# A change to a kernel

A Trainium2 kernel in raw Bass. Each change is traced through the code before it is run; then its result is given, and at the end why.

## The inputs

The reference program's inputs, by name, type and shape:

~~~text
x: float32 [2, 2048, 512]
ctx_1024: float32 [2, 77, 512]
g_xattn: float32 [1]
g_ffn: float32 [1]
L0_xattn_w_q: float32 [512, 512]
L0_xattn_w_k: float32 [512, 512]
L0_xattn_w_v: float32 [512, 512]
L0_xattn_w_o: float32 [512, 512]
L0_ffn_W_fc: float32 [2048, 512]
L0_ffn_ln_w: float32 [2048]
L0_ffn_ln_b: float32 [2048]
L0_ffn_W_proj: float32 [512, 2048]
~~~

## The kernel

This version passes the check below. Parts that the changes do not touch are left out, as marked.

~~~python
import concourse.bass as bass
from concourse import mybir
from contextlib import ExitStack
P = 128
B, T, D = 2, 2048, 512
S = 77
NH, HD = 16, 32
HF = 2048
DB = D // P
HB = HF // P
NP = T // P
HS = NH * S
NJ = -(-HS // P)
HPB = P // HD
VW = HD + 1
NCHUNK = 16
CW = 2 * HF * D // P // NCHUNK
GT = 4
NG = 2 * NP // GT
AHEAD = 3
LN_EPS = 1e-5
GAMMA_EPS = 1e-6
X_SCALE = 2.0 ** 11
W_SCALE = 2.0 ** 15
Q_SHIFT = 2.0 ** -20
P_SCALE = 2.0 ** 12
# ... lines 27 to 32 stand in the diff
    return min(P, HS - P * j)
SIDE = 6
LAST = 2 * SIDE
def head_at(t, r):
    return SIDE * (r // 2) + 2 * t + r % 2 if t < DB - 1 else LAST + r
def build(nc, x, ctx_t, wq_t, wk_t, wv_t, wo_t, w_ffn, lnw, lnb, gates, out):
    f32, f16, bf16 = mybir.dt.float32, mybir.dt.float16, mybir.dt.bfloat16
    ALU = mybir.AluOpType
    ACT = mybir.ActivationFunctionType
    AX = mybir.AxisListType
    ds = bass.ds
    x_v = x.rearrange("b (i p) d -> p i b d", p=P)
# ... lines 45 to 47 left out
    with keep:
        def sb(stack, name, shape, dt=f32):
            return stack.enter_context(nc.sbuf_tensor(name, shape, dt))
        def sem(name):
            return keep.enter_context(nc.semaphore(name))
# ... lines 53 to 56 left out
        ident = sb(keep, "ident", [P, P])
# ... lines 58 to 86 left out
        Z_BANKS = (6, 0)
        def norm_x(i, for_pool=False):
# ... lines 89 to 99 left out
            nc.vector.tensor_scalar(ve[:], mv[:, i % 2, :, 1], LN_EPS, X_SCALE ** -2, ALU.add, ALU.mult).then_inc(ve_ready, 1)
        def scale_x(i):
            nc.vector.wait_ge(rs_ready, i + 1)
            for s in range(2):
                nc.vector.tensor_scalar(xn[:, s, :], xs[:, ds(i, 1), s, :].rearrange("p a n -> p (a n)"),
                                        mv[:, i % 2, s, 0:1], rs[:, s:s + 1], ALU.subtract, ALU.mult).then_inc(xn_ready, 1)
        def norm_group(g, tiles=range(GT), rest=True):
# ... lines 107 to 117 left out
            nc.vector.tensor_scalar(g_ve[:], g_mv[:, :, 1], LN_EPS, X_SCALE ** -2, ALU.add, ALU.mult).then_inc(g_ve_ready, 1)
        def scale_group(g, tiles=range(GT)):
            nc.vector.wait_ge(g_rs_ready, g)
            for tt in tiles:
                nc.vector.tensor_scalar(g_xn[:, tt, :], xs_tiles[:, ds(GT * g + tt, 1), :].rearrange("p a n -> p (a n)"),
                                        g_mv[:, tt, 0:1], g_rs[:, tt:tt + 1], ALU.subtract, ALU.mult).then_inc(g_xn_ready, 1)
# ... lines 124 to 129 left out
        with att:
            wq = sb(att, "wq", [P, 2, DB, D], f16)
            wo = sb(att, "wo", [P, 2, DB, D], f16)
# ... lines 133 to 144 left out
            sc = sb(att, "sc", [P, 8])
            osc = sb(att, "osc", [P, 1])
            psum = keep.enter_context(nc.psum_tensor("psum", [P, 8 * 512], f32))
            sc_ps = psum[:, 0:3 * 512]
            T0, T1, T2, Q, O = (psum[:, 512 * n:512 * (n + 1)] for n in range(3, 8))
            x_in, xt_prod, xt_hi, xt_ready, q_prod, q_hi, q_ready, sc_prod, sc_upper = (sem("a_" + n) for n in (
                "x_in", "xt_product", "xt_hi", "xt_ready", "q_product", "q_hi", "q_ready", "scores_product", "scores_upper"))
            maxd, shifted, expd, abs_done, wo_hi, wo_lo = (sem("a_" + n) for n in ("maxima", "scores_shifted", "exp_done", "abs_done", "wo_hi", "wo_lo"))
            wf_in = [sem(f"a_wf_in{k}") for k in range(2)]
            ax_hi, ax_lo = sem("a_x_hi"), sem("a_x_lo")
            ax_turned = [sem("a_x_turned0"), sem("a_x_turned1")]
# ... lines 156 to 161 stand in the diff
                    last = nc.tensor.transpose(to[:, k * P:(k + 1) * P], xn[:, s, k * P:(k + 1) * P], ident[:])
                last.then_inc(xt_prod, 1)
            def project_q(i, half, par, to, turned=False, between=None):
                if turned:
                    for s in range(2):
                        nc.tensor.wait_ge(ax_turned[s], 16 * i - 16)
                else:
                    nc.tensor.wait_ge(xt_ready, 2 * i + 2)
                for t in range(2 * half, 2 * half + 2):
                    if t % 2 and between is not None:
                        between()
                    for n, (a, b) in enumerate(QKV_ORDER):
                        for k in range(DB):
                            last = nc.tensor.matmul(to[:, (t % 2) * 2 * P:(t % 2 + 1) * 2 * P],
# ... lines 176 to 178 left out
            def score_tile(q, s, t, k, to):
                rows, h0 = slice(2 * HD * k, 2 * HD * (k + 1)), head_at(t, 2 * k)
                c0 = 512 * k + 2 * t * S if t < DB - 1 else 1024 + 2 * k * S
                return [(to[:, c0:c0 + 2 * S], q[rows, a, t, s * P:(s + 1) * P], kd[rows, b, s, h0 * S:(h0 + 2) * S])
                        for a, b in QKV_ORDER]
            def scores(i, s, par, to):
                nc.tensor.wait_ge(q_ready, 2 * i + 2)
                upper, lower = ([score_tile(qs[par], s, t, k, to) for t in range(DB)] for k in range(2))
# ... lines 187 to 199 left out
            def x_low(i, s, bank_):
                nc.vector.wait_ge(xt_hi, 2 * i + s + 1)
                nc.vector.tensor_tensor(xts[i][:, 1, :, s * P:(s + 1) * P], bank_[:, :].rearrange("p (k n) -> p k n", k=DB),
                                        xts[i][:, 0, :, s * P:(s + 1) * P], ALU.subtract).then_inc(xt_ready, 1)
            def q_high(i, half, par, bank_):
                nc.scalar.wait_ge(q_prod, 2 * i + half + 1)
                nc.scalar.mul(qs[par][:, 0, 2 * half:2 * half + 2, :],
                              bank_[:, :].rearrange("p (t n) -> p t n", t=2), Q_SHIFT).then_inc(q_hi, 1)
            def q_low(i, half, par, bank_):
                nc.vector.wait_ge(q_hi, 2 * i + half + 1)
                nc.vector.scalar_tensor_tensor(qs[par][:, 1, 2 * half:2 * half + 2, :].rearrange("p t n -> p (t n)"),
# ... lines 211 to 216 stand in the diff
                nc.scalar.wait_ge(ax_turned[s], 16 * i - 32)
                again = isinstance(i, int) and i >= NP
                tile = xs[:, ds(i - NP if again else i, 1), s, :].rearrange("p a n -> p (a n)")
                full = nc.scalar.activation(xn[:, s, :], tile, ACT.Identity, bias=shift[:, s:s + 1], scale=rs[:, s:s + 1])
                if again:
                    full.then_inc(g_xn_ready, 1)
                nc.scalar.activation(axh[:, s, 0, :], tile, ACT.Identity, bias=shift[:, s:s + 1],
                                     scale=rs[:, s:s + 1]).then_inc(ax_hi, 1)
            def shift_scores(tile, s, banks=sc_ps):
                nc.vector.wait_ge(sc_prod, tile + 1)
                n = 2 * tile
# ... lines 228 to 240 left out
            def exp(n, s):
                nc.scalar.wait_ge(shifted, n + 1)
                nc.scalar.activation(pr[:, s, 0:HS], pr[:, s, 0:HS], ACT.Exp, scale=esc[:]).then_inc(expd, 1)
            tmp = ExitStack()
            with tmp:
# ... lines 246 to 257 left out
                X0_BANKS, Q0_BANKS, X1_BANKS = (T2, Q), (O, THIRD), (T2, Q)
                TOPS = ((0, 2, THIRD), (2, 3, T2), (3, 5, O))
# ... lines 260 to 265 left out
                (ident_made, spread_zero, spread_made, rows_prod, rows_read, kd_zero, vs_zero, vs_ones, max_qk, max_o, max_v,
                 k_prod, v_prod, qkseq, oseq, vseq, pseq, sc_qk, sc_v, sc_o,
# ... lines 268 to 280 left out
                with nc.Block() as block:
                    @block.sync
                    def _(sp):
# ... lines 284 to 293 left out
                        sp.dma_start(wo_r, wo_t.rearrange(blocks, p=P)).then_inc(s_wo, 16)
# ... lines 295 to 301 left out
                    def _(pool):
                        g = nc.gpsimd
                        g.memset(ident[:], 0.0)
# ... lines 305 to 309 left out
                        g.affine_select(out=ident[:], in_=ident[:], compare_op=ALU.not_equal, fill=1.0, base=0,
# ... lines 311 to 315 left out
                            pool.wait_ge(ve_ready, i + 1)
                            g.tensor_tensor(rs[:], ve[:], neg_half[:, 0:2], ALU.pow).then_inc(rs_ready, 1)
                        def kd_low(h):
                            pool.wait_ge(kd_hi, h + 1)
                            if h:
                                pool.wait_ge(kd_lo, h)
                            (hi, hi4), (lo, lo4), k = kd_grid(0, h), kd_grid(1, h), k_rows(h)
                            for b in range(2):
                                g.tensor_tensor(lo[:, b], k[:, b, 0:DB - 1], hi[:, b], ALU.subtract)
                            g.tensor_tensor(lo4, k[:, :, DB - 1], hi4, ALU.subtract).then_inc(kd_lo, 1)
                        rstd(0)
                        rstd(1)
# ... lines 328 to 333 stand in the diff
                        pe.wait_ge(s_cx, 16)
                        for k in range(DB):
                            pe.wait_ge(s_wk[k], 16)
                            for t in range(DB):
                                last = mm(k_ps[:, t, :], wk_r[:, k, t * P:(t + 1) * P], cx[:, k, :],
                                          start=(k == 0 and t % 2 == 0), stop=(k == DB - 1 and t % 2 == 1), skip_group_check=True)
                        last.then_inc(k_prod, 1)
                        pe.wait_ge(ident_made, 1)
                        def top_row(n, ready, count):
                            c0, c1, bank_ = TOPS[n]
                            pe.wait_ge(ready, count)
                            for c in range(c0, c1):
                                last = mm(bank_[0:1, P * (c - c0):P * (c - c0 + 1)], mx[:, c:c + 1], ident[:],
# ... lines 347 to 356 left out
                                          start=(k == 0), stop=(k == DB - 1))
                                if k == 0 and at is not None:
                                    at()
                            last.then_inc(v_prod, 1)
                        def rows(ns):
                            for n in ns:
                                part, b, half = ROWS[n]
                                if n >= len(ROW_BANKS):
                                    pe.wait_ge(rows_read, n - len(ROW_BANKS) + 1)
                                for j in range(NJH * half, NJH * (half + 1)):
                                    for slot in range(3):
                                        h = min(heads_of(j)[0] + slot, NH - 1)
# ... lines 369 to 376 stand in the diff
                        project_v(1)
                        pe.wait_ge(wq_split, DB)
                        project_q(0, 0, 0, Q0_BANKS[0], between=lambda: top_row(1, max_v, 1))
                        spread_top(1)
                        pe.wait_ge(q_ready, 1)
                        project_q(0, 1, 0, Q0_BANKS[1], between=lambda: top_row(2, max_o, 2))
                        pe.wait_ge(sc_v, 1)
                        transpose_x(1, 0, X1_BANKS[0])
                        transpose_x(1, 1, X1_BANKS[1])
                        pe.wait_ge(kd_lo, HPB)
                        scores(0, 0, 0, sc_ps)
                        project_q(1, 0, 1, Q)
                        pe.wait_ge(shifted, 1)
                        scores(0, 1, 0, sc_ps)
                        spread_top(2)
                        pe.wait_ge(spread_made, 1)
                        pe.wait_ge(vs_lo, 1)
                        rows(range(0, 3))
# ... lines 395 to 400 stand in the diff
                        x_high(0, 0, X0_BANKS[0])
                        x_high(0, 1, X0_BANKS[1])
                        act.wait_ge(sc_qk, 1)
                        for k in range(DB):
                            a.activation(wq[:, 0, k], wq_r[:, k], ACT.Copy, scale=sc[:, 0:1]).then_inc(wq_hi, 1)
                        a.activation(ks[:], k_ps, ACT.Copy, scale=sc[:, 1:2]).then_inc(k_scaled, 1)
                        act.wait_ge(k_scaled, 1)
                        act.wait_ge(kd_zero, 2)
                        for h in range(HPB):
                            hi, hi4 = kd_grid(0, h)
                            a.copy(hi, k_rows(h)[:, :, 0:DB - 1])
                            a.copy(hi4, k_rows(h)[:, :, DB - 1]).then_inc(kd_hi, 1)
# ... lines 413 to 416 left out
                        a.activation(wk_r, wo_r, ACT.Abs, accum_out=mx[:, 3:4]).then_inc(max_o, 1)
                        q_high(0, 0, 0, Q0_BANKS[0])
                        act.wait_ge(sc_v, 1)
                        act.wait_ge(vs_ones, 1)
                        a.activation(vs[0:S, 0, :, :, 0:HD], v_ps.rearrange("p b (h c) -> p b h c", c=HD), ACT.Copy,
                                     scale=sc[0:S, 2:3]).then_inc(vs_hi, 1)
                        q_high(0, 1, 0, Q0_BANKS[1])
                        x_high(1, 0, X1_BANKS[0])
                        x_high(1, 1, X1_BANKS[1])
                        act.wait_ge(wf_in[0], 16)
                        a.activation(wf[:, 2], wf[:, 2], ACT.Abs, accum_out=asum[:, 0:1]).then_inc(abs_done, 1)
# ... lines 428 to 437 stand in the diff
                    @block.vector
                    def _(dve):
                        v = nc.vector
                        def find_top(n):
                            c0, c1, bank_ = TOPS[n]
                            dve.wait_ge(mx_row, n + 1)
                            v.tensor_reduce(tops[0:1, c0:c1], bank_[0:1, 0:P * (c1 - c0)].rearrange("p (c k) -> p c k", k=P),
                                            AX.X, ALU.max).then_inc(top_found, 1)
                        def scale_of(n, seq):
                            c0, c1, bank_ = TOPS[n]
                            dve.wait_ge(top_spread, n + 1)
# ... lines 449 to 452 left out
                            return v.tensor_scalar(sc[:, c0:c1], inv[:, c0:c1], W_SCALE, None, ALU.mult)
# ... lines 454 to 460 left out
                        for j in range(NJ):
                            for slot in range(3):
                                r = S * (heads_of(j)[0] + slot) - P * j
                                r0, r1 = max(r, 0), min(r + S, P, HS - P * j)
                                if r1 > r0:
                                    last = v.tensor_copy(spread[:, slot, P * j + r0:P * j + r1], ident[:, r0 - r:r1 - r])
# ... lines 467 to 475 left out
                        x_low(0, 0, X0_BANKS[0])
                        x_low(0, 1, X0_BANKS[1])
# ... lines 478 to 481 left out
                        for k in range(DB):
                            dve.wait_ge(wq_hi, k + 1)
                            v.scalar_tensor_tensor(wq[:, 1, k], wq_r[:, k], sc[:, 0:1], wq[:, 0, k],
                                                   ALU.mult, ALU.subtract).then_inc(wq_split, 1)
# ... lines 486 to 488 left out
                        v.tensor_tensor(prod[:, 0:1], big[:, 0:1], big[:, 1:2], ALU.mult).then_inc(pseq, 1)
                        dve.wait_ge(pseq, 1)
                        v.tensor_scalar(esc[:], prod[:, 0:1], HD ** -0.5 / (X_SCALE * W_SCALE * Q_SHIFT * W_SCALE), None, ALU.mult)
# ... lines 492 to 495 left out
                        q_low(0, 0, 0, Q0_BANKS[0])
                        dve.wait_ge(vs_hi, 1)
                        for b in range(2):
                            last = v.scalar_tensor_tensor(vs[0:S, 1, b, :, 0:HD], v_ps[:, b, :].rearrange("p (h c) -> p h c", c=HD),
                                                          sc[0:S, 2:3], vs[0:S, 0, b, :, 0:HD], ALU.mult, ALU.subtract)
                        last.then_inc(vs_lo, 1)
                        q_low(0, 1, 0, Q0_BANKS[1])
                        x_low(1, 0, X1_BANKS[0])
                        x_low(1, 1, X1_BANKS[1])
                        shift_scores(0, 0)
                        find_top(2)
                        q_low(1, 0, 1, Q)
                        scale_of(2, oseq).then_inc(sc_o, 1)
# ... lines 509 to 511 left out
                        v.tensor_tensor(prod[:, 1:2], big[:, 3:4], big[:, 2:3], ALU.mult).then_inc(pseq, 1)
                        dve.wait_ge(pseq, 2)
                        dve.wait_ge(th_done, 1)
                        v.tensor_scalar(osc[:], prod[:, 1:2], th[:, 0:1], 1.0 / (W_SCALE * W_SCALE), ALU.mult, ALU.mult)
            run = ExitStack()
            NWC = 3
            with run:
# ... lines 519 to 522 left out
                wc = [sb(run, f"wc{k}", [P, CW]) for k in range(NWC)]
# ... lines 524 to 547 left out
                w_in = [sem(f"a_w_in{k}") for k in range(NWC)]
                with nc.Block() as block:
                    @block.sync
                    def _(sp):
# ... lines 552 to 556 left out
                            sp.dma_start(wf[:, 2 - c % 2], w_ffn[2 * c:2 * c + 2].rearrange("c p n -> p c n")).then_inc(wf_in[c % 2], 16)
                        def load_chunk(c):
                            if c >= NWC:
                                sp.wait_ge(w_done, c - NWC + 1)
                            sp.dma_start(wc[c % NWC][:], w_ffn[c:c + 1].rearrange("c p n -> p (c n)")).then_inc(w_in[c % NWC], 16)
                        def turn_x(i, s):
                            sp.wait_ge(ax_lo, 2 * (i - 2) + s + 1)
                            if i < NP:
                                sp.wait_ge(q_prod, 2 * i - 2)
                                to = xts[i % 2][:, :, :, s * P:(s + 1) * P]
                            else:
                                sp.wait_ge(q_prod, 2 * NP - 2)
# ... lines 569 to 576 stand in the diff
                            if n >= 2:
                                sp.wait_ge(o_prod, n - 1)
                            sp.dma_start_transpose(ot[:, s].rearrange("p a k n -> p (a k) n"),
                                                   oh[:, s].rearrange("p a n -> p (a n)")).then_inc(o_turned[s], 16)
                        for i in range(NP):
# ... lines 582 to 587 stand in the diff
                                sp.wait_ge(x_in, 16 * i + 48)
                                load_x(i + 5)
                            if i:
                                for c in range(sum(CHUNKS[0:i - 1]), sum(CHUNKS[0:i])):
# ... lines 592 to 600 stand in the diff
                        def rstd(i):
                            pool.wait_ge(aseq, 2 * i + 2)
                            pool.wait_ge(ax_hi, 2 * i - 4)
                            g.tensor_scalar(less_mean[:], mv[:, i % 2, :, 0], -1.0, None, ALU.mult)
                            g.tensor_scalar(ve[:], mv[:, i % 2, :, 1], LN_EPS, X_SCALE ** -2, ALU.add, ALU.mult).then_inc(ve_ready, 1)
                            pool.wait_ge(ve_ready, i + 1)
                            g.tensor_tensor(rs[:], ve[:], neg_half[:, 0:2], ALU.pow).then_inc(rs_ready, 1)
                            pool.wait_ge(rs_ready, i + 1)
                            g.tensor_tensor(shift[:], less_mean[:], rs[:], ALU.mult).then_inc(shift_ready, 1)
                        def x_low(i, s):
                            pool.wait_ge(ax_hi, 2 * i - 4 + s + 1)
                            g.tensor_tensor(axh[:, s, 1, :], xn[:, s, :], axh[:, s, 0, :], ALU.subtract).then_inc(ax_lo, 1)
# ... lines 613 to 622 left out
                        def weights_below(c):
                            w = c // 8
                            pool.wait_ge(w_in[c % NWC], 16 * (c // NWC) + 16)
# ... lines 626 to 629 left out
                            g.tensor_scalar(wb[:, c % 2], wc[c % NWC][:], thr[:, 1, w:w + 1], None, ALU.is_lt).then_inc(w_cmp, 1)
                        def weight_pieces():
                            g.tensor_scalar(wsc[:], lnw_s[:], inv[:, 4:5], G_SCALE, ALU.mult, ALU.mult).then_inc(fseq, 1)
                            pool.wait_ge(fseq, 1)
                            g.tensor_copy(parts[:, :, 0], wsc[:])
                            g.tensor_copy(parts[:, :, 3], lnb_s[:]).then_inc(fseq, 1)
                            pool.wait_ge(fseq, 2)
                            g.tensor_tensor(rest[:, 0, :], wsc[:], parts[:, :, 0], ALU.subtract)
                            g.tensor_tensor(rest[:, 1, :], lnb_s[:], parts[:, :, 3], ALU.subtract).then_inc(fseq, 1)
                            pool.wait_ge(fseq, 3)
                            g.tensor_copy(parts[:, :, 1], rest[:, 0, :])
                            g.tensor_copy(parts[:, :, 4], rest[:, 1, :]).then_inc(fseq, 1)
                            pool.wait_ge(fseq, 4)
                            g.tensor_tensor(parts[:, :, 2], rest[:, 0, :], parts[:, :, 1], ALU.subtract)
                            g.tensor_tensor(parts[:, :, 5], rest[:, 1, :], parts[:, :, 4], ALU.subtract).then_inc(pieces, 1)
                        for i in range(NP):
                            for s in range(2):
# ... lines 647 to 655 stand in the diff
                                    weights_below(c)
                        weight_pieces()
                        for n in range(NL - 3, NL - 1):
                            add_branch(n)
                        group_rstd(1)
                    @block.tensor
                    def _(pe):
                        mm = nc.tensor.matmul
                        def transpose_p(n, s):
                            pe.wait_ge(expd, n + 1)
                            for c, (j0, j1) in enumerate(PT_BLOCKS):
                                if c == 1 and not (isinstance(n, int) and n == 0):
                                    pe.wait_ge(normed, n)
                                for j in range(j0, j1):
                                    last = nc.tensor.transpose(P_BANKS[c][:, (j - j0) * P:(j - j0 + 1) * P],
                                                               pr[:, s, P * j:P * (j + 1)], ident[:])
                                last.then_inc(pt_prod, 1)
                        def weigh_v(n, s):
                            first = [True, True]
                            for j in range(NJ):
# ... lines 676 to 680 left out
                                for ha, hb, side in parts:
                                    for m, (a, b) in enumerate(QKV_ORDER):
                                        final = m == 2 and (hb == 7 and j == 4 or j == NJ - 1)
                                        last = mm(V_BANKS[side][:, (ha % 8) * VW:(hb % 8 + 1) * VW],
                                                  pt[:, s, a, P * j:P * (j + 1)],
                                                  vd[:, b, s, j, (ha - h0) * VW:(hb - h0 + 1) * VW],
                                                  start=first[side], stop=final, skip_group_check=True)
                                        first[side] = False
                            last.then_inc(pv_prod, 1)
                        def transpose_o(n, s, to):
                            pe.wait_ge(normed, n + 1)
                            if to is O:
                                pe.wait_ge(x_done, n)
# ... lines 694 to 700 stand in the diff
                                pe.wait_ge(o_turned[s], 16 * pair + 16)
# ... lines 702 to 708 stand in the diff
                            if 2 in products:
                                last.then_inc(o_prod, 1)
                        def first_up(h):
                            for s in range(2):
                                pe.wait_ge(ax_turned[s], 16 * NP)
                            pe.wait_ge(w_done, NCHUNK // 2)
                            to = psum[:, 512 * Z_BANKS[h]:512 * (Z_BANKS[h] + 1)]
                            for k in range(DB):
                                for a in range(2):
                                    last = mm(to, wfc[:, k, h * P:(h + 1) * P], g_xt[:, a, k, :],
                                              start=(k == 0 and a == 0), stop=(k == DB - 1 and a == 1))
                            last.then_inc(z_prod, 1)
                        def gamma_sums(w):
                            pe.wait_ge(asum_done, w + 1)
                            mm(O[:, 0:1], ones[:], asum2[:, w:w + 1], start=True, stop=True).then_inc(g_prod, 1)
                        def half(i, s, par, n=None, gamma=None):
                            n = 2 * i + s
                            known = n if isinstance(n, int) else 4
                            pe.wait_ge(shifted, n)
                            scores(i, s, par, sc_ps)
                            if known >= 1:
                                transpose_p(n - 1, 1 - s)
                            if gamma is not None:
                                pe.wait_ge(x_done, n - 3)
                                gamma_sums(gamma)
                            pe.wait_ge(q_ready, n + 2)
                            project_q(i + 1, s, 1 - par, Q, turned=(known >= 2))
# ... lines 736 to 744 stand in the diff
                            n = NL - 1 + s
                            pe.wait_ge(shifted, n)
                            scores(NP - 1, s, 1, sc_ps)
                            transpose_p(n - 1, 1 - s)
# ... lines 749 to 754 stand in the diff
                            half(i, 1, i % 2, gamma={PW // 2: 0, PW: 1}.get(i))
                        with pe.Fori(0, TURNS) as m:
                            for k in range(2):
                                for s in range(2):
                                    half(2 * m + PW + 1 + k, s, (PW + 1 + k) % 2)
                        for i in range(PW + 1 + 2 * TURNS, NP - 1):
                            half(i, 0, i % 2)
                            half(i, 1, i % 2)
                        last_half(0)
                        last_half(1)
                        project_o(NL - 2, 1, pair=NP - 2)
                        transpose_p(NL, 1)
                        transpose_o(NL - 1, 0, O)
# ... lines 768 to 770 left out
                        project_o(NL - 1, 0, products=(0,))
                        transpose_o(NL, 1, OT_LAST)
                        project_o(NL - 1, 0, products=(1, 2))
                        first_up(1)
                        project_o(NL, 1, to=O_LAST)
                    @block.scalar
                    def _(act):
# ... lines 778 to 782 left out
                        def o_high(n, s, pair, known):
                            act.wait_ge(normed, n + 1)
                            if known >= 2:
                                act.wait_ge(o_turned[s], 16 * pair)
# ... lines 787 to 790 left out
                        def o_out(n, s, known):
                            act.wait_ge(o_prod, n + 1)
                            if known >= 2:
                                act.wait_ge(x_added, n - 1)
                            a.activation(branch[:, s, :], O[:, :], ACT.Copy, scale=osc[:]).then_inc(x_done, 1)
# ... lines 796 to 798 left out
                        def half(i, s, par, sums=False):
                            n = 2 * i + s
                            known = n if isinstance(n, int) else 8
                            if known >= 2:
                                o_high(n - 2, s, i - 1, known - 2)
                            if known >= 1:
                                p_high(n - 1, 1 - s)
                            exp(n, s)
                            q_high(i + 1, s, 1 - par, Q)
                            if known:
                                scale_x_on_act(i + AHEAD - 1 + s, 1 - s)
                            if known >= 3:
                                o_out(n - 3, 1 - s, known - 3)
                            if sums:
                                abs_sum(n - 1)
                        def last_half(s):
                            n = NL - 1 + s
                            o_high(n - 2, s, NP - 2, n - 2)
                            p_high(n - 1, 1 - s)
                            exp(n, s)
# ... lines 819 to 830 stand in the diff
                            half(i, 1, i % 2, sums=(i < PW))
                        with act.Fori(0, TURNS) as m:
                            for k in range(2):
                                for s in range(2):
                                    half(2 * m + PW + 1 + k, s, (PW + 1 + k) % 2)
                        for i in range(PW + 1 + 2 * TURNS, NP - 1):
                            half(i, 0, i % 2)
                            half(i, 1, i % 2)
                        last_half(0)
                        last_half(1)
                        o_out(NL - 2, 1, NL)
                        p_high(NL, 1)
                        o_high_last(NL - 1, 0, O)
# ... lines 844 to 846 left out
                    def _(dve):
                        v = nc.vector
                        def p_low(n, s):
                            for c, (j0, j1) in enumerate(PT_BLOCKS):
                                dve.wait_ge(pt_hi, 3 * n + c + 1)
                                v.scalar_tensor_tensor(pt[:, s, 1, P * j0:P * j1], P_BANKS[c][:, 0:P * (j1 - j0)], P_SCALE,
                                                       pt[:, s, 0, P * j0:P * j1], ALU.mult, ALU.subtract).then_inc(pt_ready, 1)
                        def norm_o(n, s):
# ... lines 855 to 858 left out
                            v.tensor_tensor(o[:, s, :].rearrange("p (a h c) -> p a h c", a=2, h=8), values,
                                            rc[:, s, :].rearrange("p (a h) -> p a h", a=2).unsqueeze(3).broadcast_to([P, 2, 8, HD]),
                                            ALU.mult).then_inc(normed, 1)
# ... lines 862 to 865 left out
                        def ternarize(c):
                            w = c // 8
                            dve.wait_ge(w_cmp, c + 1)
                            v.scalar_tensor_tensor(wt[:, c, :], wc[c % NWC][:], thr[:, 0, w:w + 1], wb[:, c % 2],
                                                   ALU.is_gt, ALU.subtract).then_inc(w_done, 1)
                        def add_branch(n, s, at):
                            dve.wait_ge(o_prod, n + 1)
                            tile = xs[:, n // 2, s, :]
                            v.scalar_tensor_tensor(tile, at[:, :], osc[:], tile, ALU.mult, ALU.add).then_inc(x_done, 1)
# ... lines 875 to 877 left out
                        def thresholds(w):
                            dve.wait_ge(g_prod, w + 1)
                            v.tensor_scalar(thr[:, 0, w:w + 1], O[:, 0:1], 1.0 / (HF * D), GAMMA_EPS, ALU.mult, ALU.add).then_inc(tseq, 1)
                            dve.wait_ge(tseq, 2 * w + 1)
                            v.tensor_scalar(thr[:, 1, w:w + 1], thr[:, 0, w:w + 1], -0.5, None, ALU.mult).then_inc(tseq, 1)
                            dve.wait_ge(tseq, 2 * w + 2)
                            v.tensor_scalar(thr[:, 0, w:w + 1], thr[:, 1, w:w + 1], -1.0, None, ALU.mult).then_inc(thr_made, 1)
# ... lines 885 to 901 left out
                        def half(i, s, par, stats, gamma=None):
                            n = 2 * i + s
                            known = n if isinstance(n, int) else 4
# ... lines 905 to 909 left out
                            if known >= 1:
                                p_low(n - 1, 1 - s)
                            if known in (2, 3):
                                for k in range(2 * s, 2 * s + 2):
                                    dve.wait_ge(wo_hi, k + 1)
                                    v.scalar_tensor_tensor(wo[:, 1, k], wo_r[:, k], sc[:, 3:4], wo[:, 0, k],
                                                           ALU.mult, ALU.subtract).then_inc(wo_lo, 1)
                            q_low(i + 1, s, 1 - par, Q)
                            if stats:
                                stats(i + 1, s)
                            if known >= 1:
                                for c in chunks_of(n - 1):
                                    ternarize(c)
                            if known >= 1:
                                norm_o(n - 1, 1 - s)
                        def last_half(s):
                            n = NL - 1 + s
                            shift_scores(n, s)
# ... lines 928 to 935 stand in the diff
                        stats_ahead(1, 0)
                        norm_o(0, 0)
                        stats_ahead(1, 1)
                        for i in range(1, PW + 1):
                            half(i, 0, i % 2, stats_ahead)
                            half(i, 1, i % 2, stats_ahead, gamma={PW // 2: 0, PW: 1}.get(i))
                        for i in range(PW + 1, NP - 1):
                            for s in range(2):
                                half(i, s, i % 2, stats_ahead if i < NP - 2 else None)
                        last_half(0)
                        last_half(1)
                        p_low(NL, 1)
                        o_low_last(NL - 1, 0, O)
# ... lines 949 to 953 left out
                        add_branch(NL - 1, 0, O)
                        add_branch(NL, 1, O_LAST)
        ffn = ExitStack()
        with ffn:
# ... lines 958 to 996 left out
            with nc.Block() as block:
                @block.sync
                def _(sp):
# ... lines 1000 to 1024 left out
                def _(pool):
# ... lines 1026 to 1054 left out
                def _(pe):
# ... lines 1056 to 1118 left out
                def _(act):
# ... lines 1120 to 1125 left out
                    def gelu(g, h, first):
# ... lines 1127 to 1129 left out
                        a_.activation(gf[:, h % GR], Z[h % NZ][:, :], ACT.Gelu, scale=1.0 / X_SCALE).then_inc(gelu_done, 1)
                    def weigh_high(g, h, first):
# ... lines 1132 to 1134 left out
                        a_.activation(gw[:, 0, h, :], gf[:, h % GR], ACT.Copy, scale=wsc[:, h:h + 1]).then_inc(gw_hi, 1)
# ... lines 1136 to 1157 left out
                def _(dve):
                    v = nc.vector
                    def x_low(g, tt):
                        dve.wait_ge(xh_ready, GT * (g - 1) + tt + 1)
                        v.tensor_tensor(xh[:, 1, tt % 2, :], g_xn[:, tt, :], xh[:, 0, tt % 2, :], ALU.subtract).then_inc(xl_ready, 1)
                    def weigh_low(g, h):
                        dve.wait_ge(gw_hi, HB * g + h + 1)
                        v.scalar_tensor_tensor(gw[:, 1, h, :], gf[:, h % GR], wsc[:, h:h + 1], gw[:, 0, h, :],
                                               ALU.mult, ALU.subtract).then_inc(gw_ready, 1)
# ... lines 1167 to 1179 left out
                    def sum_low(g, k):
                        dve.wait_ge(sums_hi, 2 * g + k + 1)
                        v.scalar_tensor_tensor(s12_half[:, 1, k, :], s12[:, k, :], S_SCALE[k], s12_half[:, 0, k, :],
                                               ALU.mult, ALU.subtract).then_inc(sums_lo, 1)
                    def moments(g):
# ... lines 1185 to 1187 left out
                        v.tensor_scalar(negm[:], SB[:, 0:GT], -1.0 / (HF * S_SCALE[0]), None, ALU.mult).then_inc(sseq, 1)
                        dve.wait_ge(sseq, 2 * g + 1)
                        v.tensor_tensor(m2[:], negm[:], negm[:], ALU.mult).then_inc(sseq, 1)
                        dve.wait_ge(sseq, 2 * g + 2)
                        v.scalar_tensor_tensor(ge[:], SB[:, GT:2 * GT], 1.0 / (HF * S_SCALE[1]), m2[:], ALU.mult, ALU.subtract).then_inc(sums_out, 1)
                        dve.wait_ge(sums_out, g + 1)
                        v.tensor_scalar(ge[:], ge[:], 0.0, LN_EPS, ALU.max, ALU.add).then_inc(ge_ready, 1)
                    def take_out(g, tt):
                        dve.wait_ge(r_prod, GT * g + tt + 1)
                        v.scalar_tensor_tensor(t1[:, tt, :], cw[:], negm[:, tt:tt + 1], R[tt][:, :], ALU.mult, ALU.add).then_inc(r_read, 1)
                    def final_scale(g):
                        dve.wait_ge(grs_ready, g + 1)
                        v.tensor_scalar(gr[:], grs[:], fsc[:], None, ALU.mult).then_inc(fin, 1)
                    def finish(g, tt, first):
# ... lines 1202 to 1208 left out
                        v.scalar_tensor_tensor(ob[:, tt % 2, :], t1[:, tt, :], gr[:, tt:tt + 1],
                                               xs_tiles[:, ds(n, 1), :].rearrange("p a n -> p (a n)"), ALU.mult, ALU.add).then_inc(ob_ready, 1)
                    def finish_in_place(g, tt):
# ... lines 1212 to 1216 left out
                        v.scalar_tensor_tensor(t1[:, tt, :], t1[:, tt, :], gr[:, tt:tt + 1],
                                               xs_tiles[:, ds(n, 1), :].rearrange("p a n -> p (a n)"), ALU.mult, ALU.add).then_inc(ob_ready, 1)
                    def group(g, par, first=False, second=False, final=False, norm_ahead=True):
                        for h in range(HB):
# ... lines 1221 to 1231 left out
                            if first and h == 4:
                                dve.wait_ge(cwb, 1)
                                v.tensor_copy(cw[:], SB[:, :])
                                v.tensor_scalar(cb[:], XB[:, :], th[:, 1:2], None, ALU.mult).then_inc(c_done, 1)
# ... lines 1236 to 1239 left out
                            if not final and h in (9, 11, 13, 15):
                                x_low(g + 1, (h - 9) // 2)
# ... lines 1242 to 1259 left out
                    v.tensor_scalar(fsc[:], big[:, 4:5], th[:, 1:2], 1.0 / G_SCALE, ALU.mult, ALU.mult)
# ... lines 1261 to 1296 left out
~~~

## The check

Each version is built for the chip and then run in the instruction-level simulator with its race detector on. The run must end, and the outputs must be finite and agree with the reference within bounds. A version can fail by a data race, a semaphore race, a deadlock, NaN or inf, wrong values, a read of memory that it has not written, or a refusal by the build. The simulator fills memory that was never written with NaN and refuses most reads of bytes that still belong to an earlier tile.

## Change 1, to the kernel above

~~~diff
--- before.py
+++ after.py
@@ -27,6 +27,7 @@
 G_SCALE = 2.0 ** 6
 S_SCALE = (2.0 ** 2, 2.0 ** -7)
 QKV_ORDER = ((0, 0), (0, 1), (1, 0))
+O_ORDER = ((0, 0), (1, 0), (0, 1))
 def heads_of(j):
     return P * j // S, min((P * j + P - 1) // S, NH - 1)
 def rows_of(j):
@@ -156,6 +157,9 @@
             wraw = wt[:].rearrange("p k n -> p (k n)").bitcast(f32).rearrange("p (w k n) -> p w k n", w=4, k=DB)
             wq_r, wk_r, wv_r, wo_r = (wraw[:, n] for n in range(4))
             wf = wt[:].rearrange("p k n -> p (k n)").bitcast(f32).rearrange("p (k a n) -> p k a n", k=4, a=2)
+            def turn_idly(count):
+                for _ in range(count):
+                    nc.tensor.matmul(O[:, 0:P], ident[:], ident[:], start=True, stop=True)
             def transpose_x(i, s, to):
                 nc.tensor.wait_ge(xn_ready, 2 * i + s + 1)
                 for k in range(DB):
@@ -211,6 +215,8 @@
                                                bank_[:, :], Q_SHIFT,
                                                qs[par][:, 0, 2 * half:2 * half + 2, :].rearrange("p t n -> p (t n)"),
                                                ALU.mult, ALU.subtract).then_inc(q_ready, 1)
+            def wo_high(k):
+                nc.gpsimd.tensor_scalar(wo[:, 0, k], wo_r[:, k], sc[:, 3:4], None, ALU.mult).then_inc(wo_hi, 1)
             def scale_x_on_act(i, s):
                 nc.scalar.wait_ge(shift_ready, i - AHEAD + 1)
                 nc.scalar.wait_ge(ax_lo, 2 * i - 5 + s)
@@ -328,6 +334,9 @@
                         for h in range(HPB):
                             kd_low(h)
                         rstd(2)
+                        pool.wait_ge(sc_o, 1)
+                        for k in range(2):
+                            wo_high(k)
                     @block.tensor
                     def _(pe):
                         mm = nc.tensor.matmul
@@ -369,8 +378,10 @@
                                         last = mm(ROW_BANKS[n % len(ROW_BANKS)][:, (3 * (j - NJH * half) + slot) * VW:][:, 0:VW],
                                                   spread[0:S, slot, P * j:P * (j + 1)], vs[0:S, part, b, h, :], start=True, stop=True)
                                 last.then_inc(rows_prod, 1)
+                        turn_idly(5)
                         transpose_x(0, 0, X0_BANKS[0])
                         transpose_x(0, 1, X0_BANKS[1])
+                        turn_idly(14)
                         top_row(0, max_qk, 2)
                         pe.wait_ge(s_wv, 16)
                         project_v(0, at=lambda: spread_top(0))
@@ -395,6 +406,7 @@
                         pe.wait_ge(q_ready, 3)
                         project_q(1, 1, 1, Q, between=lambda: rows(range(3, 6)))
                         rows(range(6, 8))
+                        turn_idly(4)
                     @block.scalar
                     def _(act):
                         a = nc.scalar
@@ -428,10 +440,6 @@
                         exp(0, 0)
                         q_high(1, 0, 1, Q)
                         for n, (part, b, half) in enumerate(ROWS):
-                            if n == 3:
-                                act.wait_ge(sc_o, 1)
-                                for k in range(DB):
-                                    a.activation(wo[:, 0, k], wo_r[:, k], ACT.Copy, scale=sc[:, 3:4]).then_inc(wo_hi, 1)
                             act.wait_ge(rows_prod, n + 1)
                             a.copy(vd[:, part, b, NJH * half:NJH * (half + 1)].rearrange("p j c -> p (j c)"),
                                    ROW_BANKS[n % len(ROW_BANKS)][:, 0:NJH * 3 * VW]).then_inc(rows_read, 1)
@@ -569,8 +577,6 @@
                                 to = g_xt[:, :, :, (2 * (i - NP) + s) * P:(2 * (i - NP) + s + 1) * P]
                             sp.dma_start_transpose(to.rearrange("p a k n -> p (a k) n"),
                                                    axh[:, s].rearrange("p a n -> p (a n)")).then_inc(ax_turned[s], 16)
-                        for c in range(NWC):
-                            load_chunk(c)
                         def turn_o(n):
                             s = n % 2
                             sp.wait_ge(oh_lo, n + 1)
@@ -582,6 +588,8 @@
                             if i:
                                 turn_o(2 * i - 2)
                             turn_x(i + 2, 0)
+                            if i == 0:
+                                turn_x(i + 2, 1)
                             if i < PW:
                                 load_sum(2 * i + 1)
                             if i + 5 < NP:
@@ -592,9 +600,13 @@
                                     if c + NWC < NCHUNK:
                                         load_chunk(c + NWC)
                                 turn_o(2 * i - 1)
-                            turn_x(i + 2, 1)
+                            if i:
+                                turn_x(i + 2, 1)
                             if i < PW - 1:
                                 load_sum(2 * i + 2)
+                            if i == 1:
+                                for c in range(NWC):
+                                    load_chunk(c)
                     @block.gpsimd
                     def _(pool):
                         g = nc.gpsimd
@@ -647,9 +659,16 @@
                                 n = 2 * i + s
                                 if n >= 2:
                                     o_low(n - 2)
+                                if n == 0:
+                                    x_low(i + 2, 0)
+                                    x_low(i + 2, 1)
                                 if s and i + AHEAD < NP + 2:
                                     rstd(i + AHEAD)
-                                x_low(i + 2, s)
+                                if n == 1:
+                                    for k in range(2, DB):
+                                        wo_high(k)
+                                if n >= 2:
+                                    x_low(i + 2, s)
                                 if n >= 4:
                                     add_branch(n - 4)
                                 for c in chunks_of(n):
@@ -694,7 +713,7 @@
                             for k in range(DB):
                                 last = nc.tensor.transpose(to[:, k * P:(k + 1) * P], o[:, s, k * P:(k + 1) * P], ident[:])
                             last.then_inc(ot_prod, 1)
-                        def project_o(n, s, to=O, products=range(3), pair=None):
+                        def project_o(n, s, to=O, products=range(3), pair=None, first=False):
                             if pair is None:
                                 pe.wait_ge(ot_ready, n - NL + 2)
                             else:
@@ -702,7 +721,9 @@
                                 if not (isinstance(n, int) and n == 0):
                                     pe.wait_ge(x_done, n)
                             for m in products:
-                                a, b = QKV_ORDER[m]
+                                a, b = O_ORDER[m]
+                                if m == 2 and first:
+                                    pe.wait_ge(wo_lo, DB)
                                 for k in range(DB):
                                     last = mm(to[:, :], ot[:, s, a, k, :], wo[:, b, k, :],
                                               start=(m == 0 and k == 0), stop=(m == 2 and k == DB - 1))
@@ -736,9 +757,9 @@
                             if gamma is not None:
                                 pe.wait_ge(thr_made, gamma + 1)
                             if known == 3:
-                                pe.wait_ge(wo_lo, DB)
+                                pe.wait_ge(wo_hi, DB)
                             if known >= 3:
-                                project_o(n - 3, 1 - s, pair=i - 2 + s)
+                                project_o(n - 3, 1 - s, pair=i - 2 + s, first=(known == 3))
                             if known >= 1:
                                 weigh_v(n - 1, 1 - s)
                         def last_half(s):
@@ -749,6 +770,7 @@
                             project_o(n - 3, 1 - s, pair=NP - 3 + s)
                             weigh_v(n - 1, 1 - s)
                         transpose_p(0, 0)
+                        turn_idly(6)
                         weigh_v(0, 0)
                         for i in range(1, PW + 1):
                             half(i, 0, i % 2)
@@ -819,12 +841,12 @@
                             if s == 0:
                                 scale_x_on_act(NP + 1, 1)
                             o_out(n - 3, 1 - s, n - 3)
+                        q_high(1, 1, 1, Q)
                         p_high(0, 0)
                         for s in range(2):
                             act.wait_ge(xn_ready, 5 + s)
                             a.copy(axh[:, s, 0, :], xn[:, s, :]).then_inc(ax_hi, 1)
                         exp(1, 1)
-                        q_high(1, 1, 1, Q)
                         scale_x_on_act(AHEAD, 0)
                         for i in range(1, PW + 1):
                             half(i, 0, i % 2, sums=True)
@@ -928,8 +950,8 @@
                             p_low(n - 1, 1 - s)
                             norm_o(n - 1, 1 - s)
                         scale_x(2)
+                        q_low(1, 1, 1, Q)
                         p_low(0, 0)
-                        q_low(1, 1, 1, Q)
                         dve.wait_ge(x_in, 32)
                         norm_x(AHEAD, for_pool=True)
                         dve.wait_ge(aseq, 2 * AHEAD + 2)
~~~

### Trace

1. The diff in order:
   - `O_ORDER` is a new table of product pairs.
   - `turn_idly(count)` issues matmuls `ident × ident` into `O[:, 0:P]`. `O` is PSUM bank 7.
   - `wo_high(k)` is a Pool write of `wo[:, 0, k]` from `wo_r` and `sc[:, 3:4]`, incrementing `wo_hi`.
   - Pool in block one waits `sc_o` and does k = 0, 1.
   - PE in block one gets `turn_idly(5)`, `turn_idly(14)` and a final `turn_idly(4)`.
   - ScalarE loses `act.wait_ge(sc_o, 1)` and the four `wo` activations.
   - SP moves the first `load_chunk` calls to i = 1 and `turn_x(2, 1)` earlier.
   - Pool in block two reorders `x_low` and does k = 2, 3.
   - `project_o` uses `O_ORDER` and waits `wo_lo` late.
   - PE in block two gets `turn_idly(6)`.
   - ScalarE and VectorE move `q_high(1,1)` and `q_low(1,1)` forward.

2. `O_ORDER`. Is a product lost? The pairs are (0,0), (1,0), (0,1), the same set as `QKV_ORDER`. `start` stays on m = 0, k = 0 and `stop` on m = 2, k = 3. Calls with `products=(0,)` and then `(1, 2)` still cover all three, and `2 in products` still increments `o_prod`. For m = 0 and 1, b = 0, so only `wo[:, 0]` is read. Only m = 2 reads `wo[:, 1]`.

3. Waits on `wo`. At n = 3 PE waits `wo_hi >= 4`, and before m = 2 it waits `wo_lo >= 4`. `wo_hi` gets 2 from block one and 2 from Pool at n = 1, a total of 4. VectorE at n = 2 handles k = 0, 1 and at n = 3 handles k = 2, 3, each waiting `wo_hi >= k + 1`. All increments come from Pool; the block boundary separates the two pairs. At n = 3 VectorE first needs scores(3) and `transpose_p(2)`, which PE issues before `project_o`, so there is no cycle there. Every later n runs behind that wait on the same PE queue.

4. Operands of `wo_high`. Pool reads `wo_r` in SBUF and a `[P, 1]` scalar in SBUF and writes f16 in SBUF. No PSUM is touched, so the rule in the Trainium skill's PSUM page against GpSimd access is kept. `sc_o` follows the VectorE write of `sc[:, 3:4]`. `wo_r` is quarter 3 of `wt`. `wf[:, 2]` and `wf[:, 1]` are quarters 2 and 1 (each 2 × 1024 f32), so those loads miss it. Clean.

5. SP and Pool reordering. At n = 0 Pool runs `x_low(2,0)` and `x_low(2,1)`, waiting `ax_hi` 1 and 2. ScalarE's two copies supply them after `q_high(1,1)` and `p_high(0,0)`. `rstd(3)` waits `ax_hi >= 2`, already met. `turn_x(2,0)` and `(2,1)` wait `ax_lo` 1 and 2 and `q_prod >= 2`. The three first chunks now load at the end of i = 1. At i = 1 the range `sum(CHUNKS[0:0])` to `sum(CHUNKS[0:1])` depends on `CHUNKS`, which is not printed. Nothing printed shows a chunk wanted that early.

6. `q_high(1,1)` first: it waits `q_prod >= 4`, made by block one's `project_q(1, 1, 1, Q)`. `q_low(1,1)` then waits `q_hi >= 4`. PE's `weigh_v(0,0)` needs `p_low(0,0)`, which now follows, and nothing before `q_low` waits on that product. No deadlock arises.

7. `turn_idly(5)` and `(14)`. Is `ident` read early? `pe.wait_ge(ident_made, 1)` stands earlier on the PE queue. Later writers of `O`, such as the `project_q(0, 0, ..., O)` call, `top_row(2)` and `spread_top(2)`, are on PE too, and matmuls complete in program order. The exact banks of `k_ps` and `v_ps` are not printed. `turn_idly(6)` stands at the start of block two, before any `project_o` or `gamma_sums` in `O`. These printed orders hold.

8. The final `turn_idly(4)`. Who else uses bank 7 late in block one? `TOPS[2]` is `(3, 5, O)`. PE writes it in `top_row(2, max_o, 2)` and the top is spread by `spread_top(2)`. VectorE reads it in `find_top(2)`. It comes back in `scale_of(2, oseq)`, which unpacks `c0, c1, bank_ = TOPS[n]`, waits `top_spread >= 3` and then takes the spread value. The reading line is in the left-out 449 to 452, but the unpacked `bank_` has no other use in the printed lines.

9. What orders PE's write after that read? The VectorE order is `find_top(2)`, then `q_low(1, 0, 1, Q)`, which raises `q_ready` to 3, then `scale_of(2, oseq).then_inc(sc_o, 1)`. PE after `spread_top(2)` waits `spread_made`, `vs_lo` and `q_ready >= 3`, and then `rows_read` inside `rows`. `q_ready = 3` is raised before `scale_of(2)` begins, so it proves nothing about the read of `O`.

10. Could `rows_read` close it? For n = 7 PE waits `rows_read >= 8 - len(ROW_BANKS)`. With three banks that is 5. Before the change, ScalarE's fourth copy (n = 3) stood behind `act.wait_ge(sc_o, 1)`, so `rows_read >= 4` carried the end of `scale_of(2)` to PE. The diff removes exactly that wait. ScalarE's loop now waits only for `rows_prod` before each copy. Its earlier `exp(0, 0)` and `q_high(1, 0, 1, Q)` depend on `shifted` and `q_prod`, neither of which follows `scale_of(2)`.

11. Could `O` be a row bank that already forces this order? Rows 0 to 2 are issued before the `q_ready >= 3` wait, and a first use of any row bank has no `rows_read` wait. A row bank `O` would then have raced with `scale_of(2)` in the passing version, so `O` is most plausibly not one. The new `sc_o` wait is on Pool only, and Pool raises nothing afterwards that PE awaits in block one.

12. Consequence. PE writes bank 7, partitions 0 to 127, while VectorE may be reading the spread maxima there. The Trainium skill's PSUM page says that a TensorE write and a VectorE access to one bank and quadrant at once is a collision, even at different columns. Real time may separate them, since rows 3 to 7 come first, but no semaphore does. A detector that goes by ordering would report it. If the read fell late, the scale for `wo` would be wrong as well.

13. Weighing: the `wo` split, the product order and the `turn_x` moves close. The uncovered place is the last `turn_idly(4)` against `scale_of(2)`, opened by moving the `sc_o` wait from ScalarE to Pool. It comes in block one, ahead of any wrong output. The remaining doubt is the unprinted read line and the row banks. The expected first failure is a race on bank 7.

Verdict before the run: it fails with a data race (chance of passing: 20 in 100).

### Result

The version failed with a data race.

~~~text
PsumBankConflict: PSUM bank conflict (core 0): PE WRITE(psum) and the earlier DVE READ(psum) both use PSUM bank 7, partitions 0-31, and nothing orders them: the earlier instruction is DVE instruction #77 and engine PE is only synchronized with DVE instructions through #76.
Prior Instruction I-668 : DVE TensorScalarPtr wait:S[s_maximum_spread]>=3 out=[dt.float32@big_set+3:[[8, 128], [1, 2]]] in=[dt.float32@psum_set+3840:[[4096, 128], [1, 2]], 0.000000000000000000000000000001] op0=AluOpType.max reverse0=False op1=AluOpType.bypass reverse1=False apply_transpose=False is_tensor_scalar_addr=False is_scalar_tensor_tensor=False is_tensor_tensor_scan=False negate_second_output=False  update:S[s_wo_seq]++1
Current Instruction I-485 :  PE Matmult out=[dt.float32@psum_set+3584:[[4096, 128], [1, 128]]] in=[dt.float32@ident_set:[[128, 128], [1, 128]], dt.float32@ident_set:[[128, 128], [1, 128]]] start_tensor_calc=True stop_tensor_calc=True tile_size=(128, 128) tile_position=(0, 0) 
~~~

## Trying a fix

Steps 8 to 12 found it. The DVE read is instruction #77, `in` psum 3840, waiting for 3 and raising `s_wo_seq`, in `scale_of(2, oseq)`. The PE write at 3584 is `turn_idly(4)`, ordered only through #76. PE needs the end of that scale: `sc_o`.

~~~diff
--- before.py
+++ after.py
@@ -407,4 +407,5 @@
                         project_q(1, 1, 1, Q, between=lambda: rows(range(3, 6)))
                         rows(range(6, 8))
+                        pe.wait_ge(sc_o, 1)
                         turn_idly(4)
                     @block.scalar
~~~

`sc_o` is raised by the last instruction of `scale_of(2, oseq)`, after its read of bank 7, so the four idle matmuls follow it. `spread_top(2)` and the awaited products stand earlier on PE, so no cycle arises, and Pool's wait on the same count is untouched. What remains is block two, not reached before: the unprinted `CHUNKS`, the moved loads and `turn_idly(6)`. The printed orders there hold, so a pass is likely. Chance of passing: 87 in 100.

The patched version passed the check.

The run confirms that a PE wait on `sc_o` before `turn_idly(4)` closes the race and that block two then passes; the patched version was not run on a chip. The patch cures the fault and keeps the whole change. The wait covers the rest of `scale_of(2, oseq)` as well as its bank read, so it gives up any overlap of the four idle matmuls with that work. The message shows that the read itself raises `s_wo_seq`, so a wait on that increment would order the bank access alone; that was not tried.

## Why change 1 failed

The deciding rule is in the Trainium skill's PSUM page: accesses by two engines to one bank and quadrant need an order, whatever the columns. Before the change no `turn_idly(4)` stood here to protect, and ScalarE's wait on `sc_o` before its n = 3 copy would have let a later `rows_read` carry the order to PE if there are at most four row banks. The changed version has the new write and no such wait.

On a chip an overlap raises `PSUM_COLLISION` and can corrupt the read. Rows 3 to 7 before it may keep them apart in time; not run.

The trace in hindsight. The forecast was right, by the real cause. Steps 8 to 10 decided it.

Step 12 is false in "If the read fell late, the scale for `wo` would be wrong as well": the idle matmuls write columns 0 to 127 and the read takes columns 256 and 257, so a read wholly after them finds its data intact. Only an overlapping collision could spoil it.

Step 8 rested on a left-out reading line, which I-668 confirms. Step 10's three row banks were a guess, since `ROW_BANKS` is not printed; that the old wait reached PE through `rows_read` is therefore inferred, while the missing order in the changed version is what the message reports. Step 11's inference was sound: a first use of `O` as a row bank would have been just as unordered in the passing version, and the message names the idle matmul, not a row product, as the conflicting write.

To carry over. When a change adds PSUM writes, check what orders them against the other engines' accesses to the same bank and quadrant. When it also moves or removes a semaphore wait, check whether the old wait, through a later increment, was what told the writing engine that the bank's last reader had finished. Disjoint columns of the bank do not excuse the missing order.
